# A change to a kernel

A Trainium2 kernel in raw Bass. Each change is traced through the code before it is run; then its result is given, and at the end why.

## The inputs

The reference program's inputs, by name, type and shape:

~~~text
x: float32 [8, 128, 256]
fside_S2_0: float32 [128]
ctx_2048: float32 [8, 128, 256]
L0_attn_Wq: float32 [256, 256]
L0_attn_bq: float32 [256]
L0_attn_Bq: float32 [16, 256]
L0_attn_Aq: float32 [256, 16]
L0_attn_Wk: float32 [256, 256]
L0_attn_bk: float32 [256]
L0_attn_Bk: float32 [16, 256]
L0_attn_Ak: float32 [256, 16]
L0_attn_Wv: float32 [256, 256]
L0_attn_bv: float32 [256]
L0_attn_Bv: float32 [16, 256]
L0_attn_Av: float32 [256, 16]
L0_attn_Wo: float32 [256, 256]
L0_attn_bo: float32 [256]
L0_attn_Bo: float32 [16, 256]
L0_attn_Ao: float32 [256, 16]
L0_xattn_k: float32 [16, 256]
L0_ffn_wg: float32 [256, 8]
L0_ffn_w1: float32 [8, 128, 256]
L0_ffn_w2: float32 [8, 256, 128]
~~~

## The kernel

This version passes the check below. Parts that the changes do not touch are left out, as marked.

~~~python
from contextlib import ExitStack
import concourse.bass as bass
from concourse import mybir
F32 = mybir.dt.float32
F32R = mybir.dt.float32r
I32 = mybir.dt.int32
ALU = mybir.AluOpType
ACT = mybir.ActivationFunctionType
AX = mybir.AxisListType
B = 8
S = 128
D = 256
C = D // 128
HEADS, HD = 16, 16
GROUPS = 4
GH = HEADS // GROUPS
RANK = 16
LORA = 8.0 / RANK
SCALE = HD ** -0.5
NH = 16
CH = S // NH
E, TOP, HID = 8, 4, 128
EPS = 1e-5
NEWTON = 3
NEWTON_OPS = 1 + 4 * NEWTON
MATS = 4
Q, K, V, O = range(MATS)
HALVES = 2
HB = B // HALVES
CONV_BUFS = 4
TOEP_SLOTS = CONV_BUFS
EXPERT_BUFS = 4
HID_BUFS = 4
WARM = 13
AHEAD = 2
FFN_W = C * E * HID + E * D
W_PARTS = 8
W_PART = FFN_W // W_PARTS
IDENT, BLOCK, HMASK, TRI, CONSTS = 0, 128, 256, 264, 328
def program(nc, x, xT, ctx_rows, ctx_cols, WT, loraB, loraA, bqk, bvo, skip_bias, toep, ffnT, wgT, consts, out):
    with ExitStack() as stack:
        def sb(name, shape, dt=F32):
            return stack.enter_context(nc.sbuf_tensor(name, shape, dt))
        def sem(name):
            return stack.enter_context(nc.semaphore(name))
# ... lines 46 to 60 left out
        wg_sb = sb("wg_sb", [128, C, E])
        const_sb = sb("const_sb", [128, CONSTS])
        ident = const_sb[:, IDENT:IDENT + 128]
# ... lines 64 to 81 left out
        x2 = x_sb
        stats = sb("stats", [S, HB, 6])
        moments = sb("moments", [S, HB, 2])
        nw_v = sb("nw_v", [S, HB])
        nw_h = sb("nw_h", [S, HB])
        nw_a = sb("nw_a", [S, HB])
        rstd = sb("rstd", [S, HB])
        minus_half = sb("minus_half", [S, HB])
        three_halves = sb("three_halves", [S, HB])
        vT = sb("vT", [128, B, C, S])
        skip_ctx = sb("skip_ctx", [S, B, D])
        gated = direct = skip_ctx
        z = sb("z", [128, 2, HB * C * CH * CH])
        mixT = vT
        x2T = kM[:, 0].rearrange("p c e w s -> p c (e w s)")
        x2T_hi = sb("x2T_hi", [128, C, B * S], F32R)
        x2T_lo = sb("x2T_lo", [128, C, B * S], F32R)
        gateT = sb("gateT", [E, B * S])
        gate = sb("gate", [S, B, E])
        above = sb("above", [S, B, E * E])
        ties = sb("ties", [S, B, E * E])
        rank = sb("rank", [S, B, E])
        chosen = sb("chosen", [S, B, E])
        top = sb("top", [S, B])
        soft = sb("soft", [S, B, E])
        total = sb("total", [S, B])
        weight = sb("weight", [S, B, E])
# ... lines 109 to 112 left out
        bank = [stack.enter_context(nc.psum_tensor(f"bank{i}", [128, 512], F32)) for i in range(8)]
        ps_scores, ps_turned = bank[0:2], bank[2:4]
        ps_attn, ps_qk, ps_v, ps_o = bank[4], bank[5], bank[6], bank[7]
        ps_lora = bank[4:8]
        ps_conv, ps_turn = bank[0:4], bank[6:8]
        ps_hidden, ps_expert = bank[4:6], bank[0:4]
        ld_w, ld_lora, ld_small, ld_const = [sem("ld_wqk"), sem("ld_wvo")], sem("ld_lora"), sem("ld_small"), sem("ld_const")
        ld_x, ld_ctx, ld_wg, ld_ffn = sem("ld_x"), sem("ld_ctx"), sem("ld_wg"), sem("ld_ffn")
        ld_xT = [sem("ld_xT0"), sem("ld_xT1")]
        ld_toep = [sem(f"ld_toep{i}") for i in range(TOEP_SLOTS)]
        stored = sem("stored")
        lora_done, w_ready, cleared, xb_ready = sem("lora_done"), sem("w_ready"), sem("cleared"), sem("xb_ready")
        warm_ready = sem("warm_ready")
        qk_done, v_done, qk_ready, v_ready, kM_ready = (
            sem("qk_done"), sem("v_done"), sem("qk_ready"), sem("v_ready"), sem("kM_ready"))
        scores_done, max_ready, shifted_ready, probs_ready, turned_done, probsT_ready = (
            sem("scores_done"), sem("max_ready"), sem("shifted_ready"), sem("probs_ready"), sem("turned_done"),
            sem("probsT_ready"))
        pv_done, inv_ready, attnT_ready, o_done = sem("pv_done"), sem("inv_ready"), sem("attnT_ready"), sem("o_done")
        x1_summed, x1_ready = sem("x1_summed"), sem("x1_ready")
        guessed, newton = sem("guessed"), sem("newton")
        vT_done, vT_ready, gated_ready, blocks_done, direct_ready, base_ready = (
            sem("vT_done"), sem("vT_ready"), sem("gated_ready"), sem("blocks_done"), sem("direct_ready"),
            sem("base_ready"))
        kv_ready, conv_done, z_ready, mixT_ready = sem("kv_ready"), sem("conv_done"), sem("z_ready"), sem("mixT_ready")
        mix_done, x2_summed, x2_ready = sem("mix_done"), sem("x2_summed"), sem("x2_ready")
        x2T_done, x2T_ready, gateT_done, gateT_ready, gate_done, gating, gate_exp = (
            sem("x2T_done"), sem("x2T_ready"), sem("gateT_done"), sem("gateT_ready"), sem("gate_done"),
            sem("gating"), sem("gate_exp"))
# ... lines 142 to 145 left out
        def half(n):
            return slice(HB * n, HB * n + HB)
        def w1(t, c, e):
            return t[:, c * E * HID + e * HID:c * E * HID + (e + 1) * HID]
        def w2(t, e):
            return t[:, C * E * HID + e * D:C * E * HID + (e + 1) * D]
        block = stack.enter_context(nc.Block())
        @block.sync
        def _(sp):
# ... lines 155 to 163 left out
            for u in range(TOEP_SLOTS):
                sp.dma_start(toep_sb[:, u], toep[u]).then_inc(ld_toep[u], 16)
            sp.dma_start(wg_sb[:], wgT).then_inc(ld_wg, 16)
            sp.dma_start(ffn_sb[:], ffnT[:, 0:FFN_W // 2]).then_inc(ld_ffn, 16)
            with sp.Fori(2, B - 1, 2) as i:
# ... lines 169 to 186 left out
        def _(act):
# ... lines 188 to 207 left out
            def vT_out(b):
                act.wait_ge(vT_done, b + 1)
                nc.scalar.copy(vT[:, bass.ds(b, 1)].rearrange("p o c s -> p (o c s)"), ps_v[:, D:2 * D]
                               ).then_inc(vT_ready, 1)
            def weights_hi(part, second):
                nc.scalar.copy(ffn_hi[:, bass.ds(W_PART * part, W_PART)],
                               ffn_sb[:, bass.ds(W_PART * (part - W_PARTS // 2 * second), W_PART)]).then_inc(w_hi_ready, 1)
            def step(b, slot, before=2, last=False, part=None):
                for g in range(GROUPS):
                    G = GROUPS * b + g
                    exp(G, g % 2, before == 0 and g < 2)
                    if g == 0 and not last:
                        if before:
                            act.wait_ge(scores_done, GROUPS * b)
                            act.wait_ge(kM_ready, 4 * b)
                        qk_out(b + 1, 1 - slot)
                    if g == GROUPS - 1 and before == 2:
                        vT_out(b - 2)
                    turned_out(G, g % 2, before == 0 and g < 2)
                    if g == 2 and part is not None:
                        weights_hi(part, 0)
            act.wait_ge(warm_ready, 1)
            nc.scalar.activation(warmed[:], warm[:, 0:1], ACT.Exp)
            act.wait_ge(ld_small, 48)
            qk_out(0, 0)
            step(0, 0, before=0)
            act.wait_ge(ld_ctx, 32)
            nc.scalar.activation(skip_ctx[:].rearrange("p b d -> p (b d)"), ctx_r[:].rearrange("p b d -> p (b d)"),
                                 ACT.Copy, scale=skip_sb[:, 0:1]).then_inc(skip_ready, 1)
            step(1, 1, before=1)
            act.wait_ge(ld_ffn, 16)
            with act.Fori(2, B - 3, 2) as i:
                step(i, 0, part=i - 2)
# ... lines 241 to 243 left out
            vT_out(B - 2)
            act.wait_ge(ld_ffn, 32)
            weights_hi(W_PARTS // 2, 1)
            vT_out(B - 1)
            for part in range(W_PARTS // 2 + 1, W_PARTS):
                weights_hi(part, 1)
            def x2T_out(n):
                for q in range(2):
                    pair = 2 * n + q
                    act.wait_ge(x2T_done, pair + 1)
                    for t in (x2T, x2T_hi):
                        nc.scalar.copy(t[:].rearrange("p c (b s) -> p c b s", b=B)[:, :, 2 * pair:2 * pair + 2, :],
                                       ps_turn[q][:].rearrange("p (b c s) -> p c b s", b=2, c=C)).then_inc(x2T_ready, 1)
            def gateT_out(n):
                act.wait_ge(gateT_done, n + 1)
                nc.scalar.copy(gateT[:, n * 512:(n + 1) * 512], ps_turn[0][0:E, :]).then_inc(gateT_ready, 1)
            def gate_exponent(n):
                act.wait_ge(gating, GATING_OPS * n + GATE_SHIFTED)
                nc.scalar.activation(soft[:, half(n)], soft[:, half(n)], ACT.Exp).then_inc(gate_exp, 1)
            def relu(k, e, first=False):
                act.wait_ge(h_done, k + 1)
                if not first:
                    act.wait_ge(h_split, k - HID_BUFS + 1)
                    act.wait_ge(expert_done, k - HID_BUFS + 1)
                for t in (hT, hT_hi):
                    nc.scalar.activation(t[:, e % HID_BUFS], ps_hidden[e % 2][:, 0:2 * S], ACT.Relu).then_inc(h_ready, 1)
            x2T_out(0)
            for e in range(E):
                relu(e, e, e < HID_BUFS)
                if e == 0:
                    gateT_out(0)
                if e == 1:
                    gate_exponent(0)
                if e == 6:
                    x2T_out(1)
                if e == 7:
                    gateT_out(1)
                    gate_exponent(1)
            with act.Fori(1, B // 2) as p:
                for e in range(E):
                    relu(E * p + e, e)
        @block.gpsimd
        def _(pool):
            nc.gpsimd.memset(ones[:], 0.0).then_inc(cleared, 1)
            nc.gpsimd.memset(vz[:], 0.0).then_inc(cleared, 1)
            nc.gpsimd.memset(minus_half[:], -0.5).then_inc(cleared, 1)
            nc.gpsimd.memset(three_halves[:], 1.5).then_inc(cleared, 1)
            pool.wait_ge(cleared, 1)
            nc.gpsimd.memset(ones[:, 0, 0:HD], 1.0).then_inc(cleared, 1)
            nc.gpsimd.memset(ones[:, 1, HD:2 * HD], 1.0).then_inc(cleared, 1)
            def mask_keys(b, slot):
                for c in range(C):
                    pool.wait_ge(qk_ready, 4 * b + 2 * c + 2)
                    for e in range(2):
                        nc.gpsimd.tensor_tensor(
                            kM[:, slot, c, e], kT[:, slot, c].unsqueeze(1).to_broadcast([128, GH, S]),
                            head_mask[:, e].unsqueeze(2).to_broadcast([128, GH, S]), ALU.mult).then_inc(kM_ready, 1)
            def inverse_root(call, n, steps=range(NEWTON)):
                done = NEWTON_OPS * call
                v, hv, a, y = nw_v[:, 0:n], nw_h[:, 0:n], nw_a[:, 0:n], rstd[:, 0:n]
                if 0 in steps:
                    pool.wait_ge(guessed, call + 1)
                    nc.gpsimd.tensor_tensor(hv, v, minus_half[:, 0:n], ALU.mult).then_inc(newton, 1)
                for k in steps:
                    at = done + 1 + 4 * k
                    pool.wait_ge(newton, at)
                    nc.gpsimd.tensor_tensor(a, y, y, ALU.mult).then_inc(newton, 1)
                    pool.wait_ge(newton, at + 1)
                    nc.gpsimd.tensor_tensor(a, a, hv, ALU.mult).then_inc(newton, 1)
                    pool.wait_ge(newton, at + 2)
                    nc.gpsimd.tensor_tensor(a, a, three_halves[:, 0:n], ALU.add).then_inc(newton, 1)
                    pool.wait_ge(newton, at + 3)
                    nc.gpsimd.tensor_tensor(y, y, a, ALU.mult).then_inc(newton, 1)
            def base(b, slot):
                pool.wait_ge(direct_ready, b + 1)
                row = x1[:, bass.ds(b, 1), :].rearrange("p o d -> p (o d)")
                nc.gpsimd.tensor_tensor(row, x1_now[:, slot], direct[:, bass.ds(b, 1), :].rearrange("p o d -> p (o d)"),
                                        ALU.add).then_inc(base_ready, 1)
            def products(n, h, slot, first=False):
                k = NH * n + h
                if not first:
                    pool.wait_ge(conv_done, k - CONV_BUFS + 1)
                shape = [128, HB * C, CH, CH]
                at = lambda t: t[:, half(n), :, bass.ds(CH * h, CH)].rearrange("p b c i -> p (b c) i")
                nc.gpsimd.tensor_tensor(
                    kv[:, slot].rearrange("p (m i j) -> p m i j", i=CH, j=CH), at(vT).unsqueeze(3).to_broadcast(shape),
                    at(ctx_c).unsqueeze(2).to_broadcast(shape), ALU.mult).then_inc(kv_ready, 1)
            pool.wait_ge(ld_const, 16)
            mask_keys(0, 0)
            mask_keys(1, 1)
            def with_bias(b):
                one = x_sb[:, bass.ds(b, 1), :].rearrange("p o d -> p (o d)")
                nc.gpsimd.tensor_tensor(one, one, bvo_sb[:, 1], ALU.add).then_inc(xb_ready, 1)
            def gate_direct(b, slot):
                pool.wait_ge(x1_ready, b + 1)
                nc.gpsimd.tensor_tensor(gated[:, bass.ds(b, 1), :].rearrange("p o d -> p (o d)"), x1_now[:, slot],
                                        skip_ctx[:, bass.ds(b, 1), :].rearrange("p o d -> p (o d)"), ALU.mult
                                        ).then_inc(gated_ready, 1)
            def weights_lo(part, second):
                pool.wait_ge(w_hi_ready, part + 1)
                cut = bass.ds(W_PART * part, W_PART)
                whole = ffn_sb[:, bass.ds(W_PART * (part - W_PARTS // 2 * second), W_PART)]
                nc.gpsimd.tensor_tensor(ffn_lo[:, cut], whole, ffn_hi[:, cut].bitcast(F32), ALU.subtract
                                        ).then_inc(w_lo_ready, 1)
            pool.wait_ge(ld_x, 16)
            pool.wait_ge(ld_small, 48)
            with_bias(0)
            pool.wait_ge(cleared, 6)
            def step(b, slot, before=2, last=False, part=None):
                if not last:
                    pool.wait_ge(scores_done, GROUPS * b)
                    mask_keys(b + 1, 1 - slot)
                with_bias(b)
                if before == 2:
                    gate_direct(b - 2, slot)
                inverse_root(b - 1, 1)
                if part is not None:
                    weights_lo(part, 0)
                if before == 2:
                    base(b - 2, slot)
            step(1, 1, before=1)
            pool.wait_ge(skip_ready, 1)
            with pool.Fori(2, B - 3, 2) as i:
                step(i, 0, part=i - 2)
                step(i + 1, 1, part=i - 1)
            step(B - 2, 0)
            pool.wait_ge(ld_ctx, 32)
            pool.wait_ge(vT_ready, HB)
            products(0, 0, 0, True)
            products(0, 1, 1, True)
# ... lines 374 to 383 left out
            base(B - 1, 1)
            products(0, 7, 3)
            with pool.Fori(8, NH - 3, CONV_BUFS) as i:
                for u in range(CONV_BUFS):
                    products(0, i + u, u)
            pool.wait_ge(vT_ready, B)
            with pool.Fori(0, NH - 7, CONV_BUFS) as i:
                for u in range(CONV_BUFS):
                    products(1, i + u, u)
            inverse_root(B, HB)
            for u in range(CONV_BUFS):
                products(1, NH - CONV_BUFS + u, u)
            for part in range(W_PARTS // 2, W_PARTS):
                weights_lo(part, 1)
            def split_x2T(pair):
                pool.wait_ge(x2T_ready, 2 * pair + 2)
                at = lambda t: t[:, :, 2 * S * pair:2 * S * (pair + 1)]
                nc.gpsimd.tensor_tensor(at(x2T_lo), at(x2T), at(x2T_hi).bitcast(F32), ALU.subtract).then_inc(x2T_split, 1)
            def split_hidden(k, e, first=False):
                pool.wait_ge(h_ready, 2 * k + 2)
                if not first:
                    pool.wait_ge(expert_done, k - HID_BUFS + 1)
                u = e % HID_BUFS
                nc.gpsimd.tensor_tensor(hT_lo[:, u], hT[:, u], hT_hi[:, u].bitcast(F32), ALU.subtract).then_inc(h_split, 1)
            split_x2T(0)
            split_x2T(1)
            for e in range(E):
                split_hidden(e, e, e < HID_BUFS)
                if e == 1:
                    inverse_root(B + 1, HB)
                if e == 6:
                    split_x2T(2)
                    split_x2T(3)
            with pool.Fori(1, B // 2) as p:
                for e in range(E):
                    split_hidden(E * p + e, e)
# ... lines 420 to 423 left out
        def _(dve):
            def row(t, b):
                return t[:, bass.ds(b, 1), :].rearrange("p o d -> p (o d)")
            def statistics(rows):
                n = len(rows)
                dve.drain()
                for u, r in enumerate(rows):
                    nc.vector.bn_stats(stats[:, u], r)
                dve.drain()
                for u in range(n):
                    nc.vector.bn_aggr(moments[:, u], stats[:, u])
                dve.drain()
                v, y = nw_v[:, 0:n], rstd[:, 0:n]
                nc.vector.tensor_scalar(v, moments[:, 0:n, 1], EPS, None, ALU.add)
                dve.drain()
                nc.vector.tensor_scalar(y.bitcast(I32), v.bitcast(I32), -0.5, float(0x5F3759DF), ALU.mult,
                                        ALU.add).then_inc(guessed, 1)
            def layernorm(call, rows, outs, ready):
                dve.wait_ge(newton, NEWTON_OPS * (call + 1))
                for u, (r, o) in enumerate(zip(rows, outs)):
                    nc.vector.tensor_scalar(o, r, moments[:, u, 0:1], rstd[:, u:u + 1], ALU.subtract,
                                            ALU.mult).then_inc(ready, 1)
            nc.vector.memset(warm[:], 0.0).then_inc(warm_ready, 1)
            for m in range(MATS):
# ... lines 448 to 452 left out
            def v_out(b, slot):
                dve.wait_ge(v_done, b + 1)
                for e in range(2):
                    cut = lambda t: t.rearrange("p (c w e d) -> p c w e d", c=C, w=GH, e=2)[:, :, :, e, :]
                    nc.vector.tensor_tensor(vz[:, slot, :, e, :, HD * e:HD * (e + 1)], cut(ps_v[:, 0:D]),
                                            cut(bvo_sb[:, 0]), ALU.add).then_inc(v_ready, 1)
            def shift(G, par, first=False):
# ... lines 460 to 465 left out
                nc.vector.tensor_tensor(shifted[:, par].rearrange("p (h k) -> p h k", h=GH), scores,
                                        rowmax[:, par].unsqueeze(2).to_broadcast([S, GH, S]),
                                        ALU.subtract).then_inc(shifted_ready, 1)
            def normalise(b):
                dve.wait_ge(pv_done, GROUPS * b + GROUPS)
                nc.vector.reciprocal(inv_sum[:].rearrange("p c s -> p (c s)"), ps_attn[:, D:2 * D]).then_inc(inv_ready, 1)
                dve.wait_ge(inv_ready, b + 1)
                nc.vector.tensor_tensor(attnT[:].rearrange("p c s -> p (c s)"), ps_attn[:, 0:D],
                                        inv_sum[:].rearrange("p c s -> p (c s)"), ALU.mult).then_inc(attnT_ready, 1)
            def residual(b):
                dve.wait_ge(o_done, b + 1)
                nc.vector.tensor_tensor(row(x1, b), ps_o[:, 0:D], row(x_sb, b), ALU.add).then_inc(x1_summed, 1)
                statistics([row(x1, b)])
            def direct_out(b):
                dve.wait_ge(blocks_done, b + 1)
                nc.vector.tensor_tensor(row(direct, b), ps_o[:, D:2 * D], row(ctx_r, b), ALU.mult
                                        ).then_inc(direct_ready, 1)
            def step(b, slot, before=2, last=False):
                G = GROUPS * b
                shift(G, 0, before == 0)
                shift(G + 1, 1, before == 0)
                if before:
                    normalise(b - 1)
                shift(G + 2, 0)
                if not last:
                    v_out(b + 1, 1 - slot)
                if before == 2:
                    layernorm(b - 2, [row(x1, b - 2)], [x1_now[:, slot]], x1_ready)
                shift(G + 3, 1)
                if before:
                    dve.wait_ge(xb_ready, b)
                    residual(b - 1)
                if before == 2:
                    direct_out(b - 2)
            dve.wait_ge(ld_small, 48)
            dve.wait_ge(cleared, 6)
            v_out(0, 0)
            step(0, 0, before=0)
            step(1, 1, before=1)
            dve.wait_ge(ld_ctx, 32)
            with dve.Fori(2, B - 3, 2) as i:
                step(i, 0)
# ... lines 508 to 510 left out
            def query(n, h, k, par, first=False):
                dve.wait_ge(conv_done, k + 1)
                if not first:
                    dve.wait_ge(mixT_ready, k - 1)
                nc.vector.tensor_tensor(
                    z[:, par % 2].rearrange("p (m i j) -> p m i j", i=CH, j=CH),
                    ps_conv[par][:].rearrange("p (m i j) -> p m i j", i=CH, j=CH),
                    ctx_c[:, half(n), :, bass.ds(CH * h, CH)].rearrange("p b c i -> p (b c) i").unsqueeze(3)
                    .to_broadcast([128, HB * C, CH, CH]), ALU.mult).then_inc(z_ready, 1)
            def gather(n, h, k, par):
                dve.wait_ge(z_ready, k + 1)
                nc.vector.tensor_reduce(
                    mixT[:, half(n), :, bass.ds(CH * h, CH)].rearrange("p b c i -> p (b c) i"),
                    z[:, par % 2].rearrange("p (m i j) -> p m j i", i=CH, j=CH), AX.X, ALU.add).then_inc(mixT_ready, 1)
            def two_heads(n, h, u):
                k = NH * n + h
                first = isinstance(k, int) and k == 0
                query(n, h, k, u, first)
                query(n, h + 1, k + 1, u + 1, first)
                gather(n, h, k, u)
                gather(n, h + 1, k + 1, u + 1)
# ... lines 532 to 537 left out
            layernorm(B - 1, [x1[:, B - 1]], [x1_now[:, 1]], x1_ready)
            two_heads(0, 2, 2)
            direct_out(B - 1)
            with dve.Fori(CONV_BUFS, NH - 3, CONV_BUFS) as i:
                two_heads(0, i, 0)
                two_heads(0, i + 2, 2)
            def x2_sum(n):
                for b in range(HB * n, HB * n + HB):
                    if b % 2 == 0:
                        dve.wait_ge(mix_done, b // 2 + 1)
                    dve.wait_ge(base_ready, b + 1)
                    nc.vector.tensor_tensor(x2[:, b], ps_turn[b // 2 % 2][:, (b % 2) * D:(b % 2 + 1) * D], x1[:, b],
                                            ALU.add).then_inc(x2_summed, 1)
                statistics([x2[:, b] for b in range(HB * n, HB * n + HB)])
            def x2_norm(n):
                rows = [x2[:, b] for b in range(HB * n, HB * n + HB)]
                layernorm(B + n, rows, rows, x2_ready)
            two_heads(1, 0, 0)
            two_heads(1, 2, 2)
            x2_sum(0)
            with dve.Fori(CONV_BUFS, NH - 7, CONV_BUFS) as i:
                two_heads(1, i, 0)
                two_heads(1, i + 2, 2)
            x2_norm(0)
            two_heads(1, NH - 4, 0)
            two_heads(1, NH - 2, 2)
            x2_sum(1)
            def gates(n):
                count = [GATING_OPS * n]
                def link(ins):
                    count[0] += 1
                    ins.then_inc(gating, 1)
                    dve.wait_ge(gating, count[0])
                h = half(n)
                full, pair = [S, HB, E], [S, HB, E, E]
                four = lambda t: t[:, h].rearrange("p b (e f) -> p b e f", e=E)
                dve.wait_ge(gate_done, n + 1)
                link(nc.vector.tensor_copy(gate[:, h].rearrange("p b e -> p (b e)"), (ps_expert[3], ps_turn[1])[n][:, 0:HB * E]))
                link(nc.vector.tensor_reduce(top[:, h], gate[:, h], AX.X, ALU.max))
                link(nc.vector.tensor_tensor(soft[:, h], gate[:, h], top[:, h].unsqueeze(2).to_broadcast(full), ALU.subtract))
                theirs = gate[:, h].unsqueeze(2).to_broadcast(pair)
                own = gate[:, h].unsqueeze(3).to_broadcast(pair)
                link(nc.vector.tensor_tensor(four(above), theirs, own, ALU.is_gt))
                link(nc.vector.tensor_tensor(four(ties), theirs, own, ALU.is_equal))
                link(nc.vector.tensor_tensor(ties[:, h], ties[:, h], earlier.unsqueeze(1).to_broadcast([S, HB, E * E]),
                                             ALU.mult))
                link(nc.vector.tensor_tensor(above[:, h], above[:, h], ties[:, h], ALU.add))
                link(nc.vector.tensor_reduce(rank[:, h], four(above), AX.X, ALU.add))
                link(nc.vector.tensor_scalar(chosen[:, h], rank[:, h], float(TOP), None, ALU.is_lt))
                dve.wait_ge(gate_exp, n + 1)
                link(nc.vector.tensor_tensor(soft[:, h], soft[:, h], chosen[:, h], ALU.mult))
                link(nc.vector.tensor_reduce(total[:, h], soft[:, h], AX.X, ALU.add))
                link(nc.vector.reciprocal(total[:, h], total[:, h]))
                link(nc.vector.tensor_tensor(soft[:, h], soft[:, h], total[:, h].unsqueeze(2).to_broadcast(full), ALU.mult))
                link(nc.vector.tensor_scalar(weight[:, h], soft[:, h], 1.0, None, ALU.add))
                link(nc.vector.tensor_tensor(weight[:, h], weight[:, h], soft[:, h], ALU.subtract))
                link(nc.vector.tensor_tensor(weight[:, h], weight[:, h], chosen[:, h], ALU.mult))
            def combine(p, e, first=False):
                k = E * p + e
                dve.wait_ge(expert_done, k + 1)
                for u in range(2):
                    if not first:
                        dve.wait_ge(combined, 2 * k + u - 1)
                    nc.vector.scalar_tensor_tensor(
                        out=row(x2, 2 * p + u), in0=ps_expert[e % EXPERT_BUFS][:, u * D:(u + 1) * D],
                        scalar=row(weight, 2 * p + u)[:, e:e + 1], in1=row(x2, 2 * p + u),
                        op0=ALU.mult, op1=ALU.add).then_inc(combined, 1)
            def finish(p):
                layernorm(B + 2 + p, [row(x2, 2 * p + u) for u in range(2)],
                          [row(final, 2 * p + u) for u in range(2)], final_ready)
            gates(0)
            for e in range(E):
                combine(0, e, e == 0)
                if e == 1:
                    x2_norm(1)
                if e == 6:
                    gates(1)
            statistics([x2[:, 0], x2[:, 1]])
            with dve.Fori(1, B // 2) as p:
                for e in range(E):
                    combine(p, e)
# ... lines 619 to 623 left out
        def _(pe):
# ... lines 625 to 630 left out
            def lora(m):
                for c in range(C):
                    last = mm(ps_lora[m][:, c * D:(c + 1) * D], loraB_sb[:, m, c * 128:(c + 1) * 128], loraA_sb[:, m],
                              start=True, stop=True)
                last.then_inc(lora_done, 1)
# ... lines 636 to 646 left out
            def project_v(b, slot, first=False):
                if not first:
                    pe.wait_ge(v_ready, 2 * b)
                for d in range(C):
                    last = mm(ps_v[:, 0:D], xT_sb[:, slot, d], w_sb[:, V, d], start=(d == 0), stop=(d == C - 1))
                last.then_inc(v_done, 1)
            def scores(b, g, slot, first=False):
                c, e = g // 2, g % 2
                if e == 0:
                    pe.wait_ge(qk_ready, 4 * b + 2 * c + 1)
                pe.wait_ge(kM_ready, 4 * b + 2 * c + e + 1)
                if not first:
                    pe.wait_ge(shifted_ready, GROUPS * b + g - 1)
                mm(ps_scores[e][:], qT[:, slot, c], kM[:, slot, c, e].rearrange("p w s -> p (w s)"), start=True,
                   stop=True).then_inc(scores_done, 1)
# ... lines 662 to 668 left out
            def weigh(b, g, slot, first=False):
                c, e = g // 2, g % 2
                G = GROUPS * b + g
# ... lines 672 to 701 left out
            def step(b, slot, before=2, last=False):
                for g in range(GROUPS):
                    if g < GROUPS - 1:
                        scores(b, g + 1, slot, before == 0 and g == 0)
                    elif not last:
                        scores(b + 1, 0, 1 - slot)
                    if g == 0 and not last:
                        project_qk(b + 1, 1 - slot)
                    if g == 1 and not last:
                        project_v(b + 1, 1 - slot)
                    if g == 2 and before:
                        project_o(b - 1)
                    if g == GROUPS - 1 and before == 2:
                        turn_x1(b - 2, slot, B if last else b + 2)
                        sum_channels(b - 2, b)
                    turn(GROUPS * b + g, g % 2, before == 0 and g < 2)
                    if g > 0:
                        weigh(b, g - 1, slot, before == 0)
                    elif before:
                        weigh(b - 1, GROUPS - 1, 1 - slot)
                if before == 2:
                    pe.wait_ge(vT_ready, b - 1)
            for m in (Q, K, V):
                lora(m)
            pe.wait_ge(w_ready, K + 1)
            project_qk(0, 0, True)
            pe.wait_ge(w_ready, V + 1)
            project_v(0, 0, True)
            lora(O)
            pe.wait_ge(ld_const, 16)
            pe.wait_ge(cleared, 6)
            scores(0, 0, 0, True)
            step(0, 0, before=0)
            step(1, 1, before=1)
            with pe.Fori(2, B - 3, 2) as i:
                step(i, 0)
                step(i + 1, 1)
# ... lines 739 to 741 left out
            def convolve(k, slot, first=False):
                pe.wait_ge(ld_toep[slot], 4 * (k - slot) + 16)
                pe.wait_ge(kv_ready, k + 1)
                if not first:
                    pe.wait_ge(z_ready, k - CONV_BUFS + 1)
                near, far = toep_sb[:, slot, 0], toep_sb[:, slot, 1]
                chunk = lambda t, c: t.rearrange("p (b c n) -> p b c n", b=HB, c=C)[:, :, c]
                mm(ps_conv[slot][:], near, kv[:, slot], start=True, stop=False)
                mm(chunk(ps_conv[slot][:], 1), far, chunk(kv[:, slot], 0), start=False, stop=True).then_inc(conv_done, 1)
            convolve(0, 0, True)
            project_o(B - 1)
# ... lines 753 to 758 left out
            turn_x1(B - 1, 1, B)
            pe.wait_ge(direct_ready, B - 1)
            sum_channels(B - 1, B)
            with pe.Fori(CONV_BUFS, NH - 3, CONV_BUFS) as i:
                for u in range(CONV_BUFS):
                    convolve(i + u, u)
            def turn_mix(n):
                for b in range(HB * n, HB * n + HB):
                    for c in range(C):
                        at = (b % 2) * D + c * 128
                        last = turn_block(ps_turn[b // 2 % 2][:, at:at + 128], mixT[:, b, c], ident)
                    if b % 2:
                        last.then_inc(mix_done, 1)
            def turn_x2(n):
                for b in range(HB * n, HB * n + HB):
                    pe.wait_ge(x2_ready, b + 1)
                    for c in range(C):
                        at = (b % 2) * D + c * 128
                        last = turn_block(ps_turn[b // 2 % 2][:, at:at + 128], x2[:, b, c * 128:(c + 1) * 128], ident)
                    if b % 2:
                        last.then_inc(x2T_done, 1)
            def gate_columns(n):
                pe.wait_ge(x2T_ready, 4 * n + 4)
                for c in range(C):
                    last = mm(ps_turn[0][0:E, :], wg_sb[:, c], x2T[:, c, n * 512:(n + 1) * 512], start=(c == 0),
                              stop=(c == C - 1))
                last.then_inc(gateT_done, 1)
            def gate_rows(n):
                pe.wait_ge(gateT_ready, n + 1)
                for q in range(HB):
                    b = HB * n + q
                    last = turn_block((ps_expert[3], ps_turn[1])[n][:, q * E:(q + 1) * E], gateT[:, b * S:(b + 1) * S], ident[0:E, 0:E])
                last.then_inc(gate_done, 1)
            for u in range(CONV_BUFS):
                convolve(NH + u, u)
            pe.wait_ge(mixT_ready, NH)
            pe.wait_ge(vT_ready, B)
            pe.wait_ge(direct_ready, B)
            turn_mix(0)
            with pe.Fori(CONV_BUFS, NH - 7, CONV_BUFS) as i:
                for u in range(CONV_BUFS):
                    convolve(NH + i + u, u)
            for u in range(CONV_BUFS):
                convolve(2 * NH - CONV_BUFS + u, u)
                if u == 1:
                    turn_x2(0)
# ... lines 805 to 808 left out
            def hidden(p, e, first=False):
                k = E * p + e
                if e == 0:
                    pe.wait_ge(x2T_split, p + 1)
                if not first:
                    pe.wait_ge(h_ready, 2 * k - 2)
                for c in range(C):
                    at = lambda t: t[:, c, bass.ds(2 * S * p, 2 * S)]
                    last = passes(ps_hidden[e % 2][:, 0:2 * S], w1(ffn_hi, c, e), w1(ffn_lo, c, e), at(x2T_hi), at(x2T_lo),
                                  c == 0, c == C - 1)
                last.then_inc(h_done, 1)
# ... lines 820 to 829 left out
            def pair_of_entries(p, first=False, last=False):
                for e in range(E):
                    if e + AHEAD < E:
                        hidden(p, e + AHEAD)
                    elif not last:
                        hidden(p + 1, e + AHEAD - E)
                    if first and e == 3:
                        pe.wait_ge(gating, 1)
                    expert(p, e, first and e < EXPERT_BUFS)
                    if first and e == 4:
                        turn_x2(1)
                    if first and e == 5:
                        gate_columns(1)
                    if first and e == 6:
                        gate_rows(1)
            pe.wait_ge(ld_wg, 16)
            pe.wait_ge(w_lo_ready, B)
            hidden(0, 0, True)
            hidden(0, 1, True)
            gate_columns(0)
            pe.wait_ge(z_ready, 2 * NH)
            gate_rows(0)
            pe.wait_ge(mixT_ready, 2 * NH)
            turn_mix(1)
            pair_of_entries(0, first=True)
            with pe.Fori(1, B // 2 - 1) as p:
                pair_of_entries(p)
            pair_of_entries(B // 2 - 1, last=True)
GATE_SHIFTED = 3
GATING_OPS = 16
INS = ["x", "xT", "ctx_rows", "ctx_cols", "WT", "loraB", "loraA", "bqk", "bvo", "skip_bias", "toep", "ffnT", "wgT",
       "consts"]
def kernel(**inputs):
    import numpy as np
    import concourse.bacc as bacc
    from concourse.bass_utils import run_bass_kernel_spmd
    a = {k: np.asarray(v) for k, v in inputs.items()}
    x, ctx = a["x"], a["ctx_2048"]
    names = "qkvo"
    chunked = lambda t: t.reshape(C, 128, -1).transpose(1, 0, 2)
    k = a["L0_xattn_k"]
    padded = np.zeros((NH, 128 + D), k.dtype)
    padded[:, 128:] = k
    m, l = np.arange(128)[:, None], np.arange(128)[None, :]
    toep = np.stack([padded[:, 128 + 128 * part + l - m] for part in range(2)], axis=2)
    consts = np.zeros((128, CONSTS), np.float32)
    p = np.arange(128)
    consts[p, IDENT + p] = 1
    consts[:, BLOCK:BLOCK + 128] = p[:, None] // CH == p[None, :] // CH
    for e in range(2):
        for w in range(GH):
            consts[:, HMASK + GH * e + w] = p // HD == 2 * w + e
    ex = np.arange(E)
    consts[:, TRI:TRI + E * E] = (ex[None, :] < ex[:, None]).reshape(-1)[None, :]
    arrays = {
        "x": x,
        "xT": x.reshape(B, S, C, 128).transpose(0, 3, 2, 1),
        "ctx_rows": ctx,
        "ctx_cols": ctx.reshape(B, S, C, 128).transpose(3, 0, 2, 1),
        "WT": np.stack([chunked(a[f"L0_attn_W{n}"].T) for n in names], axis=1),
        "loraB": np.stack([a[f"L0_attn_B{n}"] for n in names], axis=1),
        "loraA": np.stack([a[f"L0_attn_A{n}"].T for n in names], axis=1),
        "bqk": np.stack([a[f"L0_attn_b{n}"].reshape(C, 128).T for n in "qk"], axis=1),
        "bvo": np.stack([a[f"L0_attn_b{n}"] for n in "vo"], axis=0),
        "skip_bias": a["fside_S2_0"].reshape(S, 1),
        "toep": toep,
        "ffnT": np.concatenate([chunked(a["L0_ffn_w1"].transpose(2, 0, 1).reshape(D, E * HID)).reshape(128, -1),
                                a["L0_ffn_w2"].transpose(2, 0, 1).reshape(HID, -1)], axis=1),
        "wgT": chunked(a["L0_ffn_wg"]),
        "consts": consts,
    }
    arrays = {f"in_{n}": np.ascontiguousarray(v) for n, v in arrays.items()}
    nc = bacc.Bacc("TRN2", target_bir_lowering=False, num_devices=1)
    args = [nc.dram_tensor(f"in_{n}", arrays[f"in_{n}"].shape, mybir.dt.from_np(arrays[f"in_{n}"].dtype),
                           kind="ExternalInput").ap() for n in INS]
    out = nc.dram_tensor("out", (B, S, D), F32, kind="ExternalOutput").ap()
    program(nc, *args, out)
    r = run_bass_kernel_spmd(nc, [arrays], core_ids=[0])
    return r.results[0]["out"]
~~~

## The check

Each version is built for the chip and then run in the instruction-level simulator with its race detector on. The run must end, and the outputs must be finite and agree with the reference within bounds. A version can fail by a data race, a semaphore race, a deadlock, NaN or inf, wrong values, a read of memory that it has not written, or a refusal by the build. The simulator fills memory that was never written with NaN and refuses most reads of bytes that still belong to an earlier tile.

## Change 1, to the kernel above

~~~diff
--- before.py
+++ after.py
@@ -88,6 +88,8 @@
         rstd = sb("rstd", [S, HB])
         minus_half = sb("minus_half", [S, HB])
         three_halves = sb("three_halves", [S, HB])
+        minus_one = sb("minus_one", [S, HB])
+        offset = sb("offset", [S, HB])
         vT = sb("vT", [128, B, C, S])
         skip_ctx = sb("skip_ctx", [S, B, D])
         gated = direct = skip_ctx
@@ -116,6 +118,7 @@
         ps_lora = bank[4:8]
         ps_conv, ps_turn = bank[0:4], bank[6:8]
         ps_hidden, ps_expert = bank[4:6], bank[0:4]
+        ps_gates_T, ps_gates = (ps_hidden[1], ps_turn[0]), (ps_expert[3], ps_turn[1])
         ld_w, ld_lora, ld_small, ld_const = [sem("ld_wqk"), sem("ld_wvo")], sem("ld_lora"), sem("ld_small"), sem("ld_const")
         ld_x, ld_ctx, ld_wg, ld_ffn = sem("ld_x"), sem("ld_ctx"), sem("ld_wg"), sem("ld_ffn")
         ld_xT = [sem("ld_xT0"), sem("ld_xT1")]
@@ -131,6 +134,7 @@
         pv_done, inv_ready, attnT_ready, o_done = sem("pv_done"), sem("inv_ready"), sem("attnT_ready"), sem("o_done")
         x1_summed, x1_ready = sem("x1_summed"), sem("x1_ready")
         guessed, newton = sem("guessed"), sem("newton")
+        offset_mult, offset_ready = sem("offset_mult"), sem("offset_ready")
         vT_done, vT_ready, gated_ready, blocks_done, direct_ready, base_ready = (
             sem("vT_done"), sem("vT_ready"), sem("gated_ready"), sem("blocks_done"), sem("direct_ready"),
             sem("base_ready"))
@@ -247,6 +251,11 @@
             vT_out(B - 1)
             for part in range(W_PARTS // 2 + 1, W_PARTS):
                 weights_hi(part, 1)
+            def x2_norm(n):
+                act.wait_ge(offset_ready, n + 1)
+                for q in range(HB):
+                    nc.scalar.activation(x2[:, HB * n + q], x2[:, HB * n + q], ACT.Identity, bias=offset[:, q:q + 1],
+                                         scale=rstd[:, q:q + 1]).then_inc(x2_ready, 1)
             def x2T_out(n):
                 for q in range(2):
                     pair = 2 * n + q
@@ -256,7 +265,7 @@
                                        ps_turn[q][:].rearrange("p (b c s) -> p c b s", b=2, c=C)).then_inc(x2T_ready, 1)
             def gateT_out(n):
                 act.wait_ge(gateT_done, n + 1)
-                nc.scalar.copy(gateT[:, n * 512:(n + 1) * 512], ps_turn[0][0:E, :]).then_inc(gateT_ready, 1)
+                nc.scalar.copy(gateT[:, n * 512:(n + 1) * 512], ps_gates_T[n][0:E, :]).then_inc(gateT_ready, 1)
             def gate_exponent(n):
                 act.wait_ge(gating, GATING_OPS * n + GATE_SHIFTED)
                 nc.scalar.activation(soft[:, half(n)], soft[:, half(n)], ACT.Exp).then_inc(gate_exp, 1)
@@ -267,13 +276,15 @@
                     act.wait_ge(expert_done, k - HID_BUFS + 1)
                 for t in (hT, hT_hi):
                     nc.scalar.activation(t[:, e % HID_BUFS], ps_hidden[e % 2][:, 0:2 * S], ACT.Relu).then_inc(h_ready, 1)
+            x2_norm(0)
             x2T_out(0)
+            gateT_out(0)
             for e in range(E):
                 relu(e, e, e < HID_BUFS)
-                if e == 0:
-                    gateT_out(0)
                 if e == 1:
                     gate_exponent(0)
+                if e == 5:
+                    x2_norm(1)
                 if e == 6:
                     x2T_out(1)
                 if e == 7:
@@ -288,6 +299,7 @@
             nc.gpsimd.memset(vz[:], 0.0).then_inc(cleared, 1)
             nc.gpsimd.memset(minus_half[:], -0.5).then_inc(cleared, 1)
             nc.gpsimd.memset(three_halves[:], 1.5).then_inc(cleared, 1)
+            nc.gpsimd.memset(minus_one[:], -1.0).then_inc(cleared, 1)
             pool.wait_ge(cleared, 1)
             nc.gpsimd.memset(ones[:, 0, 0:HD], 1.0).then_inc(cleared, 1)
             nc.gpsimd.memset(ones[:, 1, HD:2 * HD], 1.0).then_inc(cleared, 1)
@@ -314,6 +326,11 @@
                     nc.gpsimd.tensor_tensor(a, a, three_halves[:, 0:n], ALU.add).then_inc(newton, 1)
                     pool.wait_ge(newton, at + 3)
                     nc.gpsimd.tensor_tensor(y, y, a, ALU.mult).then_inc(newton, 1)
+            def row_offset(call):
+                pool.wait_ge(newton, NEWTON_OPS * (call + 1))
+                nc.gpsimd.tensor_tensor(offset[:], moments[:, :, 0], rstd[:], ALU.mult).then_inc(offset_mult, 1)
+                pool.wait_ge(offset_mult, call - B + 1)
+                nc.gpsimd.tensor_tensor(offset[:], offset[:], minus_one[:], ALU.mult).then_inc(offset_ready, 1)
             def base(b, slot):
                 pool.wait_ge(direct_ready, b + 1)
                 row = x1[:, bass.ds(b, 1), :].rearrange("p o d -> p (o d)")
@@ -348,7 +365,7 @@
             pool.wait_ge(ld_x, 16)
             pool.wait_ge(ld_small, 48)
             with_bias(0)
-            pool.wait_ge(cleared, 6)
+            pool.wait_ge(cleared, 7)
             def step(b, slot, before=2, last=False, part=None):
                 if not last:
                     pool.wait_ge(scores_done, GROUPS * b)
@@ -387,14 +404,15 @@
                 for u in range(CONV_BUFS):
                     products(0, i + u, u)
             pool.wait_ge(vT_ready, B)
-            with pool.Fori(0, NH - 7, CONV_BUFS) as i:
+            with pool.Fori(0, NH // CONV_BUFS - 1) as i:
                 for u in range(CONV_BUFS):
-                    products(1, i + u, u)
+                    products(1, CONV_BUFS * i + u, u)
+                weights_lo(i + W_PARTS // 2, 1)
             inverse_root(B, HB)
+            row_offset(B)
             for u in range(CONV_BUFS):
                 products(1, NH - CONV_BUFS + u, u)
-            for part in range(W_PARTS // 2, W_PARTS):
-                weights_lo(part, 1)
+            weights_lo(W_PARTS - 1, 1)
             def split_x2T(pair):
                 pool.wait_ge(x2T_ready, 2 * pair + 2)
                 at = lambda t: t[:, :, 2 * S * pair:2 * S * (pair + 1)]
@@ -409,8 +427,10 @@
             split_x2T(1)
             for e in range(E):
                 split_hidden(e, e, e < HID_BUFS)
-                if e == 1:
-                    inverse_root(B + 1, HB)
+                if 2 <= e < 2 + NEWTON:
+                    inverse_root(B + 1, HB, (e - 2,))
+                if e == 1 + NEWTON:
+                    row_offset(B + 1)
                 if e == 6:
                     split_x2T(2)
                     split_x2T(3)
@@ -498,7 +518,7 @@
                 if before == 2:
                     direct_out(b - 2)
             dve.wait_ge(ld_small, 48)
-            dve.wait_ge(cleared, 6)
+            dve.wait_ge(cleared, 7)
             v_out(0, 0)
             step(0, 0, before=0)
             step(1, 1, before=1)
@@ -541,56 +561,56 @@
             with dve.Fori(CONV_BUFS, NH - 3, CONV_BUFS) as i:
                 two_heads(0, i, 0)
                 two_heads(0, i + 2, 2)
-            def x2_sum(n):
-                for b in range(HB * n, HB * n + HB):
-                    if b % 2 == 0:
-                        dve.wait_ge(mix_done, b // 2 + 1)
+            def x2_sum(pair):
+                dve.wait_ge(mix_done, pair + 1)
+                for b in (2 * pair, 2 * pair + 1):
                     dve.wait_ge(base_ready, b + 1)
                     nc.vector.tensor_tensor(x2[:, b], ps_turn[b // 2 % 2][:, (b % 2) * D:(b % 2 + 1) * D], x1[:, b],
                                             ALU.add).then_inc(x2_summed, 1)
-                statistics([x2[:, b] for b in range(HB * n, HB * n + HB)])
-            def x2_norm(n):
-                rows = [x2[:, b] for b in range(HB * n, HB * n + HB)]
-                layernorm(B + n, rows, rows, x2_ready)
             two_heads(1, 0, 0)
             two_heads(1, 2, 2)
             x2_sum(0)
+            x2_sum(1)
+            statistics([x2[:, b] for b in range(HB)])
             with dve.Fori(CONV_BUFS, NH - 7, CONV_BUFS) as i:
                 two_heads(1, i, 0)
                 two_heads(1, i + 2, 2)
-            x2_norm(0)
             two_heads(1, NH - 4, 0)
             two_heads(1, NH - 2, 2)
-            x2_sum(1)
             def gates(n):
                 count = [GATING_OPS * n]
-                def link(ins):
+                def issue(ins, reads_next=None):
                     count[0] += 1
                     ins.then_inc(gating, 1)
-                    dve.wait_ge(gating, count[0])
+                    if reads_next is not None:
+                        dve.wait_ge(gating, GATING_OPS * n + reads_next)
+                def link(ins):
+                    issue(ins, count[0] + 1 - GATING_OPS * n)
                 h = half(n)
                 full, pair = [S, HB, E], [S, HB, E, E]
                 four = lambda t: t[:, h].rearrange("p b (e f) -> p b e f", e=E)
-                dve.wait_ge(gate_done, n + 1)
-                link(nc.vector.tensor_copy(gate[:, h].rearrange("p b e -> p (b e)"), (ps_expert[3], ps_turn[1])[n][:, 0:HB * E]))
-                link(nc.vector.tensor_reduce(top[:, h], gate[:, h], AX.X, ALU.max))
-                link(nc.vector.tensor_tensor(soft[:, h], gate[:, h], top[:, h].unsqueeze(2).to_broadcast(full), ALU.subtract))
                 theirs = gate[:, h].unsqueeze(2).to_broadcast(pair)
                 own = gate[:, h].unsqueeze(3).to_broadcast(pair)
-                link(nc.vector.tensor_tensor(four(above), theirs, own, ALU.is_gt))
-                link(nc.vector.tensor_tensor(four(ties), theirs, own, ALU.is_equal))
+                dve.wait_ge(gate_done, n + 1)
+                link(nc.vector.tensor_copy(gate[:, h].rearrange("p b e -> p (b e)"), ps_gates[n][:, 0:HB * E]))
+                issue(nc.vector.tensor_reduce(top[:, h], gate[:, h], AX.X, ALU.max))
+                issue(nc.vector.tensor_tensor(four(above), theirs, own, ALU.is_gt))
+                issue(nc.vector.tensor_tensor(four(ties), theirs, own, ALU.is_equal), 2)
+                issue(nc.vector.tensor_tensor(soft[:, h], gate[:, h], top[:, h].unsqueeze(2).to_broadcast(full),
+                                              ALU.subtract), 4)
                 link(nc.vector.tensor_tensor(ties[:, h], ties[:, h], earlier.unsqueeze(1).to_broadcast([S, HB, E * E]),
                                              ALU.mult))
                 link(nc.vector.tensor_tensor(above[:, h], above[:, h], ties[:, h], ALU.add))
                 link(nc.vector.tensor_reduce(rank[:, h], four(above), AX.X, ALU.add))
-                link(nc.vector.tensor_scalar(chosen[:, h], rank[:, h], float(TOP), None, ALU.is_lt))
+                issue(nc.vector.tensor_scalar(chosen[:, h], rank[:, h], float(TOP), None, ALU.is_lt))
                 dve.wait_ge(gate_exp, n + 1)
-                link(nc.vector.tensor_tensor(soft[:, h], soft[:, h], chosen[:, h], ALU.mult))
+                link(nc.vector.scalar_tensor_tensor(out=soft[:, h], in0=rank[:, h], scalar=float(TOP), in1=soft[:, h],
+                                                    op0=ALU.is_lt, op1=ALU.mult))
                 link(nc.vector.tensor_reduce(total[:, h], soft[:, h], AX.X, ALU.add))
                 link(nc.vector.reciprocal(total[:, h], total[:, h]))
                 link(nc.vector.tensor_tensor(soft[:, h], soft[:, h], total[:, h].unsqueeze(2).to_broadcast(full), ALU.mult))
-                link(nc.vector.tensor_scalar(weight[:, h], soft[:, h], 1.0, None, ALU.add))
-                link(nc.vector.tensor_tensor(weight[:, h], weight[:, h], soft[:, h], ALU.subtract))
+                link(nc.vector.scalar_tensor_tensor(out=weight[:, h], in0=soft[:, h], scalar=1.0, in1=soft[:, h],
+                                                    op0=ALU.add, op1=ALU.subtract))
                 link(nc.vector.tensor_tensor(weight[:, h], weight[:, h], chosen[:, h], ALU.mult))
             def combine(p, e, first=False):
                 k = E * p + e
@@ -605,11 +625,12 @@
             def finish(p):
                 layernorm(B + 2 + p, [row(x2, 2 * p + u) for u in range(2)],
                           [row(final, 2 * p + u) for u in range(2)], final_ready)
+            x2_sum(2)
             gates(0)
+            x2_sum(3)
+            statistics([x2[:, b] for b in range(HB, B)])
             for e in range(E):
                 combine(0, e, e == 0)
-                if e == 1:
-                    x2_norm(1)
                 if e == 6:
                     gates(1)
             statistics([x2[:, 0], x2[:, 1]])
@@ -729,7 +750,7 @@
             project_v(0, 0, True)
             lora(O)
             pe.wait_ge(ld_const, 16)
-            pe.wait_ge(cleared, 6)
+            pe.wait_ge(cleared, 7)
             scores(0, 0, 0, True)
             step(0, 0, before=0)
             step(1, 1, before=1)
@@ -762,13 +783,12 @@
             with pe.Fori(CONV_BUFS, NH - 3, CONV_BUFS) as i:
                 for u in range(CONV_BUFS):
                     convolve(i + u, u)
-            def turn_mix(n):
-                for b in range(HB * n, HB * n + HB):
+            def turn_mix(pair):
+                for b in (2 * pair, 2 * pair + 1):
                     for c in range(C):
                         at = (b % 2) * D + c * 128
                         last = turn_block(ps_turn[b // 2 % 2][:, at:at + 128], mixT[:, b, c], ident)
-                    if b % 2:
-                        last.then_inc(mix_done, 1)
+                last.then_inc(mix_done, 1)
             def turn_x2(n):
                 for b in range(HB * n, HB * n + HB):
                     pe.wait_ge(x2_ready, b + 1)
@@ -780,14 +800,14 @@
             def gate_columns(n):
                 pe.wait_ge(x2T_ready, 4 * n + 4)
                 for c in range(C):
-                    last = mm(ps_turn[0][0:E, :], wg_sb[:, c], x2T[:, c, n * 512:(n + 1) * 512], start=(c == 0),
+                    last = mm(ps_gates_T[n][0:E, :], wg_sb[:, c], x2T[:, c, n * 512:(n + 1) * 512], start=(c == 0),
                               stop=(c == C - 1))
                 last.then_inc(gateT_done, 1)
             def gate_rows(n):
                 pe.wait_ge(gateT_ready, n + 1)
                 for q in range(HB):
                     b = HB * n + q
-                    last = turn_block((ps_expert[3], ps_turn[1])[n][:, q * E:(q + 1) * E], gateT[:, b * S:(b + 1) * S], ident[0:E, 0:E])
+                    last = turn_block(ps_gates[n][:, q * E:(q + 1) * E], gateT[:, b * S:(b + 1) * S], ident[0:E, 0:E])
                 last.then_inc(gate_done, 1)
             for u in range(CONV_BUFS):
                 convolve(NH + u, u)
@@ -795,6 +815,7 @@
             pe.wait_ge(vT_ready, B)
             pe.wait_ge(direct_ready, B)
             turn_mix(0)
+            turn_mix(1)
             with pe.Fori(CONV_BUFS, NH - 7, CONV_BUFS) as i:
                 for u in range(CONV_BUFS):
                     convolve(NH + i + u, u)
@@ -843,20 +864,20 @@
                     if first and e == 6:
                         gate_rows(1)
             pe.wait_ge(ld_wg, 16)
+            gate_columns(0)
+            pe.wait_ge(mixT_ready, 2 * NH)
+            turn_mix(B // 4)
+            gate_rows(0)
+            turn_mix(B // 4 + 1)
             pe.wait_ge(w_lo_ready, B)
             hidden(0, 0, True)
             hidden(0, 1, True)
-            gate_columns(0)
-            pe.wait_ge(z_ready, 2 * NH)
-            gate_rows(0)
-            pe.wait_ge(mixT_ready, 2 * NH)
-            turn_mix(1)
             pair_of_entries(0, first=True)
             with pe.Fori(1, B // 2 - 1) as p:
                 pair_of_entries(p)
             pair_of_entries(B // 2 - 1, last=True)
-GATE_SHIFTED = 3
-GATING_OPS = 16
+GATE_SHIFTED = 5
+GATING_OPS = 15
 INS = ["x", "xT", "ctx_rows", "ctx_cols", "WT", "loraB", "loraA", "bqk", "bvo", "skip_bias", "toep", "ffnT", "wgT",
        "consts"]
 def kernel(**inputs):
~~~

### Trace

1. The hunks in order, without judgement.
- New SBUF `minus_one`, `offset`, each [128, 4] fp32.
- `ps_gates_T` = (bank 5, bank 6) and `ps_gates` = (bank 3, bank 7); semaphores `offset_mult`, `offset_ready`.
- ScalarE: new `x2_norm`; `gateT_out` reads `ps_gates_T[n]`; order is `x2_norm(0)`, `x2T_out(0)`, `gateT_out(0)`, then relus, with `x2_norm(1)` at e == 5.
- GpSimd: a fifth early memset, `row_offset`, `cleared` waits 6 to 7, `weights_lo` of parts 4 to 6 inside the product loop, Newton for call B+1 split over e = 2, 3, 4.
- VectorE: `x2_sum` per pair, `x2_norm` removed, `gates` cut to 15 ops with fewer waits.
- TensorE: `turn_mix` per pair, gate matmuls moved ahead of `hidden`, the `z_ready` 2*NH wait removed. Constants 5 and 15.

2. `cleared`: ones, vz, minus_half, three_halves, minus_one, then two writes into `ones` make 7. GpSimd, VectorE and TensorE wait for 7. `minus_one` is therefore written before `row_offset` reads it.

3. Is `row_offset` ordered on GpSimd, whose cores program order does not synchronise? Call B = 8 waits `newton` 13*9 = 117. Call 8 starts at 104, adds 1 + 4*3 = 13, and its last increment is on `y*a`, so 117 means `rstd` is final. The second multiply waits `offset_mult` 1 (2 for call 9). `moments` was written by `bn_aggr`, followed by `dve.drain()` and only then the `guessed` increment. The result is -mean*rstd, and Identity gives x*rstd - mean*rstd. Per-partition [128,1] scale and bias are legal ScalarE operands. In-place `x2` is read by `bn_stats` before a drain, so the ScalarE write comes after that read.

4. Split Newton: e = 2 has `steps=(0,)`, so the `hv` multiply runs once and waits `guessed` 10. Base is 117; k = 0 waits 118 to 121, k = 1 starts at 122, k = 2 ends at 130. `row_offset(9)` waits 13*10 = 130 at e == 4, in the same iteration after k = 2. The counts agree.

5. VectorE lost its `newton` waits for calls 8 and 9. Can the next `statistics` overwrite `moments` or `rstd` while GpSimd or ScalarE still reads them? Second-half statistics follow `gates(0)`, which waits `gate_done` 1. Backwards: `gate_rows(0)` waits `gateT_ready` 1, from `gateT_out(0)`, which waits `gate_columns(0)`, which waits `x2T_ready` 4, from `x2T_out(0)`, from `turn_x2(0)`, which waits `x2_ready` 4. That last comes from all four activations, which waited `offset_ready` 1. All readers are complete. The third statistics follow `gates(1)`, with the same chain through `x2_ready` 8. The rewrite of `offset` for call 9 waits `guessed` 10, after that first chain.

6. Bank 5 for `gate_columns(0)`: the former user is `ps_qk`, whose ScalarE reader was finished in attention. `gateT_out(0)` reads it; the next writer is `hidden(0, 1)`, behind `gate_rows(0)` on TensorE, which waited `gateT_ready` 1. No collision is possible there.

7. Bank 3 for `gate_rows(0)`: the wait `z_ready` 2*NH is gone. Can the last `query` still be reading bank 3? `pe.wait_ge(mixT_ready, 2 * NH)` now precedes it, and gather k = 31 first does `dve.wait_ge(z_ready, 32)`. The query has completed, which also covers banks 0 to 2. The later `expert(0, 3)` stands behind the `gating` 1 wait, and increment 1 is still the copy out of bank 3.

8. Banks 6 and 7: `turn_mix(0)`, `turn_mix(1)` write pairs 0 and 1, read by `x2_sum(0)`, `x2_sum(1)`. `turn_x2(0)` rewrites them after `x2_ready`, whose chain runs through `guessed` after both sums. `turn_mix(2)` and `turn_mix(3)` rewrite them after `x2T_ready` 4, so `x2T_out(0)` has read both. `turn_x2(1)` waits `x2_ready` 5 onward, past `x2_sum(2)`, `x2_sum(3)`. `gate_columns(1)` on bank 6 waits `x2T_ready` 8, and `gate_rows(1)` on bank 7 follows it. `mix_done` reaches 1, 2, 3, 4, one per pair, as the new waits ask.

9. `gates` numbering: 1 copy, 2 top, 3 above, 4 ties (then wait 2), 5 soft (then wait 4), 6 ties mask, 7 above sum, 8 rank, 9 chosen, 10 masked soft, 11 total, 12 reciprocal, 13 soft scaled, 14 weight, 15 weight masked. Does any op read unfinished bytes? Op 5 reads `top` after wait 2. Op 6 reads `ties` after wait 4. Op 7 reads `above` from op 3 after wait 6. Op 10 reads `rank` after wait 8 and the exponentiated `soft` after `gate_exp`. Op 15 reads `chosen` from op 9 after wait 14. ScalarE waits 15n + 5, and op 5 writes `soft`; the Trainium skill calls the VectorE queue strict FIFO, so op 6 cannot supply the fifth count first. The total is 15. `(rank < 4) * soft` and `(soft + 1) - soft` compute what the earlier pairs computed.

10. Deadlock round the first half. GpSimd's loop has i = 0..2: products h = 0..11, parts 4, 5, 6, then part 7 after the last four products. `w_hi_ready` 5 to 8 come from ScalarE ahead of `x2_norm(0)`; `vT_ready` B, already awaited, stands after `weights_hi(4)`, and parts 5 to 7 add no wait. The middle product, h = 8, waits `conv_done` 21. VectorE issues the half-0 statistics before its loop, so `guessed` 9 arrives independently of the last products. `convolve(28)` waits `kv_ready` 29, which follows `row_offset(8)`. `turn_x2(0)` then waits only on ScalarE.

11. Deadlock in the expert phase. VectorE sits in `gates(0)` until ScalarE passes `relu(1)`, which needs `hidden(0, 1)`; TensorE reaches that without waiting on `gates`. Then `guessed` 10 comes, while GpSimd may be waiting after `split_hidden(2)`. `split_hidden(4)` needs `relu(4)` and `expert_done` 1. `x2_norm(1)` follows `relu(5)`, whose `hidden(0, 5)` is issued at TensorE's e = 3. `turn_x2(1)` follows expert 4 and needs only `offset_ready` 2, made at GpSimd's e = 4. `x2T_out(1)` follows `relu(6)`, whose `hidden(0, 6)` is issued at TensorE's e = 4, before `turn_x2(1)`. `relu(7)` uses `hidden(0, 7)`, at e = 5, so `gate_rows(1)` at e = 6 is met. No cycle appears in the printed lines.

12. The body of `expert` and the placement of `ffn_lo` are partly left out, so its extra waits and any aliasing of `ffn_lo` cannot be read; neither is judged. The two new tensors hold 32 bytes per partition.

13. Nothing found leads to a failure. The riskiest new accesses are GpSimd's and ScalarE's reads of the shared `moments` and `rstd` now that VectorE no longer waits on `newton`; `dve.wait_ge(gate_done, n + 1)` closes them through the chain of step 5. The bank 3 reuse is closed by `pe.wait_ge(mixT_ready, 2 * NH)`. The forecast is that the version passes.

Verdict before the run: it passes the check (chance of passing: 88 in 100).

### Result

The version passed the check.

## Why change 1 passed

A near version failed with a data race:

~~~text
RaceCondition: Single-core race (core 0)
READ(gate) without proper synchronization with prior op WRITE(gate) which is DVE instruction #279, but this READ is only synchronized with DVE instructions through #276.
Prior Instruction I-2087 : DVE TensorCopy wait:S[gate_done]>=2 out=[dt.float32@gate_set+32:[[64, 128], [1, 32]]] in=[dt.float32@bank7_set:[[512, 128], [1, 32]]]  update:S[gating]++1
Current Instruction I-2089 : DVE TensorReduce wait:S[gating]>=15 out=[dt.float32@top_set+4:[[8, 128], [1, 4]]] in=[dt.float32@gate_set+32:[[64, 128], [8, 4], [1, 8]]] op=AluOpType.max axis=AxisListType.X  update:S[gating]++1
~~~

From that version to this one:

~~~diff
--- before.py
+++ after.py
@@ -878,5 +878,5 @@
             pair_of_entries(B // 2 - 1, last=True)
 GATE_SHIFTED = 5
-GATING_OPS = 14
+GATING_OPS = 15
 INS = ["x", "xT", "ctx_rows", "ctx_cols", "WT", "loraB", "loraA", "bqk", "bvo", "skip_bias", "toep", "ffnT", "wgT",
        "consts"]
~~~

The place most easily broken is the self-synchronisation inside `gates`. The change drops one operation, fusing `weight`'s add and subtract, so each call issues 15 increments of `gating`: copy, top, above, ties, soft, ties mask, above sum, rank, chosen, masked soft, total, reciprocal, scaled soft, weight, masked weight. `GATING_OPS = 15` must equal that count, because `count = [GATING_OPS * n]` and `issue` turn it into the absolute wait values of the second call.

The near version has `GATING_OPS = 14`. There `gates(0)` still makes 15 increments, but `gates(1)` starts counting at 14, so the wait after its copy is for 15. That value was already reached by `gates(0)`. The message shows it: `I-2089`, the max reduce, carries `wait:S[gating]>=15` and reads `gate` while the copy `I-2087`, waiting on `S[gate_done]>=2`, is not covered. With 15 the wait is 16, which only that copy can supply.

The rule comes from the code's arithmetic and the message. The Trainium skill's Vector engine page adds that the pipeline drain after each operation does not make a same-engine read after write safe, and names a semaphore among the remedies. By the same arithmetic `gate_exponent(1)` would wait for 19 instead of 20, which the fourth operation of `gates(1)` already supplies before `soft` is written (not run).

On a chip. No chip run of this version is shown, and a pass in the simulator leaves that open.

The trace in hindsight. Step 9 decided it: it numbers the operations to 15, equal to `GATING_OPS`, and places `soft` fifth, equal to `GATE_SHIFTED`. It did not spell out that the second call's first wait becomes 16, the value the near version gets wrong, and step 13 names the `moments` and `rstd` reads as riskiest instead. The pass settles, for the simulator, the doubts of steps 5, 7, 10 and 11, and step 12's left-out `expert` body and `ffn_lo` placement, on which no judgement rested.

To carry over. When a change adds, removes or fuses operations in a chain that increments one semaphore over several calls, recount the increments per call against the constant that offsets the later calls' waits, and work out the second call's first wait by hand.
